# A change to a kernel

A Trainium2 kernel in raw Bass. Each change is traced through the code before it is run; then its result is given, and at the end why.

## The inputs

From the reference program:

~~~python
kernel_name = 'mk_adaln_d1_jaxref_r4_19ba95'
~~~

The reference program's inputs, by name, type and shape:

~~~text
L0_attn_u: float32 [2, 2048, 512]
L0_attn_W_in: float32 [2320, 512]
L0_attn_W_conv: float32 [1280, 1, 4]
L0_attn_b_conv: float32 [1280]
L0_attn_dt_bias: float32 [16]
L0_attn_A_log: float32 [16]
L0_attn_Dp: float32 [16]
L0_attn_norm_w: float32 [1024]
L0_attn_W_out: float32 [512, 1024]
L0_ffn_wq_gate: int32 [1408, 512]
L0_ffn_s_gate: float32 [1408]
L0_ffn_wq_up: int32 [1408, 512]
L0_ffn_s_up: float32 [1408]
L0_ffn_wq_down: int32 [512, 1408]
L0_ffn_s_down: float32 [512]
L0_c: float32 [2, 512]
L0_wmod: float32 [512, 3072]
~~~

## The kernel

This version passes the check below. Parts that the changes do not touch are left out, as marked.

~~~python
from contextlib import ExitStack
import concourse.bass as bass
from concourse import mybir
F32 = mybir.dt.float32
FR = mybir.dt.float32r
I32 = mybir.dt.int32
ALU = mybir.AluOpType
ACT = mybir.ActivationFunctionType
AX_X = mybir.AxisListType.X
P = 128
EPS = 1e-5
FLOOR = 0.25
# ... lines 13 to 20 left out
def wait(eng, sem, n, per, c):
    v = count(n, per, c)
    if v > 0:
        eng.wait_ge(sem, v)
# ... lines 25 to 28 left out
def column_halves(nc, out, lhsT, rhs):
    for i in (0, P // 2):
        s = slice(i, i + P // 2)
        mm = nc.tensor.matmul(out[s, :], lhsT[:, s], rhs, start=True, stop=True, tile_position=(0, i))
    return mm
def spread_gate(nc, dve, out, cols, done):
    nc.vector.tensor_copy(out, cols.unsqueeze(2).broadcast_to([P, out.shape[1], P])).then_inc(done, 1)
class Setup:
    ROWS = 3
    GROUP = 32
    def __init__(self, nc, T, A, sem):
        self.nc, self.T, self.A = nc, T, A
        KD = T.D // P
        Z, X0 = T.DI - T.ZQ, T.DI + T.H
        self.c_in, self.param_in, self.row_in, self.wout_in = (
            sem(s) for s in ("c_in", "param_in", "row_in", "wout_in"))
        self.mod_in = [[sem(f"mod_in{s}_{half}") for half in range(2)] for s in range(6)]
        self.silu_c_done, self.mod_done, self.mod_read, self.cols_done, self.cols_read = (
            sem(s) for s in ("silu_c_done", "mod_done", "mod_read", "cols_done", "cols_read"))
        self.gate_step, self.spread_done, self.rows_done, self.rows_read = (
            sem(s) for s in ("gate_step", "spread_done", "rows_done", "rows_read"))
        self.param_turned, self.param_read = sem("param_turned"), sem("param_read")
        self.win_high, self.win_low, self.const_step = sem("win_high"), sem("win_low"), sem("const_step")
        self.a_done, self.a_ready, self.wout_scaled = sem("a_done"), sem("a_ready"), sem("wout_scaled")
        self.wout_high, self.wout_low = sem("wout_high"), sem("wout_low")
        self.wide_cleared, self.pick_done = sem("wide_cleared"), sem("pick_done")
# ... lines 55 to 62 left out
        self.win_in = [sem(f"win_in{i}") for i in range(len(self.stage))]
        half = lambda t, h: t[:, h * 2 * T.D:(h + 1) * 2 * T.D].rearrange("p (k n) -> p k n", n=T.D)
        both = lambda t: [half(flat(t), h) for h in range(2)]
# ... lines 66 to 68 left out
        self.mod_rows = [flat(A.zdt[1])[:, 0:T.D], A.XD[:, 0:T.D]]
# ... lines 70 to 72 left out
        self.wo_stage = [A.ob[:], A.xr[:], A.S[0][:, 0:T.D], A.S[1][:, 0:T.D], A.S[1][:, T.D:2 * T.D],
                         A.yt[:, 0:T.D], A.yt[:, T.D:2 * T.D]]
# ... lines 75 to 77 left out
        T, A = self.T, self.A
# ... lines 79 to 88 left out
    def sync(self, sp, load_x):
        nc, T, A = self.nc, self.T, self.A
        KF = len(self.wo_stage)
        w_mod = T.wmod.rearrange("(k p) (s n) -> s p k n", p=P, s=6)
        w_in = T.winT.rearrange("(k p) n -> p k n", p=P)
        def section(s):
            for half in range(2):
                k = slice(2 * half, 2 * half + 2)
# ... lines 97 to 124 left out
        nc, T, A = self.nc, self.T, self.A
# ... lines 126 to 172 left out
    def read_gate_row(self, act, b):
        act.wait_ge(self.rows_done, b + 1)
        self.nc.scalar.activation(self.T.gate_row[b][:], self.A.psum[5 + b][:], ACT.Copy).then_inc(self.rows_read, 1)
    def wout_hi(self, act):
        A = self.A
        act.wait_ge(self.wout_in, 16 * (len(self.wo_stage) + 1))
        for k, w in enumerate(self.wo_stage):
            self.nc.scalar.activation(A.Wohi[:, k, :], w, ACT.Identity, scale=A.normw[:, k:k + 1]) \
                .then_inc(self.wout_high, 1)
    def wout_scale(self, act):
        A, KF = self.A, len(self.wo_stage)
# ... lines 184 to 188 left out
    def wout_lo(self, dve, k):
        A, w = self.A, self.wo_stage[k]
        dve.wait_ge(self.wout_high, k + 1)
        self.nc.vector.scalar_tensor_tensor(A.Wolo[:, k, :], w, A.normw[:, k:k + 1],
                                            A.Wohi[:, k, :].bitcast(F32), ALU.mult, ALU.subtract) \
            .then_inc(self.wout_low, 1)
    def read_params(self, dve):
        nc, T, A = self.nc, self.T, self.A
# ... lines 197 to 202 left out
    def vector(self, dve, stats, norm, split_h):
        stats()
        dve.wait_ge(self.const_step, 6)
        self.nc.vector.tensor_reduce(self.A.pick[:], self.A.ident[:].rearrange("p (k j) -> p j k", j=self.GROUP)[:, 0:2, :],
                                     AX_X, ALU.add).then_inc(self.pick_done, 1)
# ... lines 208 to 214 left out
    def minus_A(self, dve):
        nc, A = self.nc, self.A
        dve.wait_ge(self.a_done, 1)
        nc.vector.tensor_scalar(A.negA[:], A.negA[:], -1.0, None, ALU.mult).then_inc(self.a_ready, 1)
        dve.wait_ge(self.a_ready, 1)
    def vectors(self, dve, s):
        i = (0, 1, 3, 4).index(s)
        dve.wait_ge(self.cols_done, s + 1)
        self.nc.vector.tensor_scalar(self.T.modc[:, i], self.cols[s], float(i % 2), None, ALU.add) \
            .then_inc(self.cols_read, 1)
    def gate(self, dve, s):
# ... lines 226 to 228 left out
        nc.vector.tensor_scalar(t[:], self.cols[s], 0.0, 2.0, ALU.is_ge, ALU.mult).then_inc(self.gate_step, 1)
        dve.wait_ge(self.gate_step, 4 * i + 1)
        nc.vector.tensor_scalar(t[:], t[:], -1.0, None, ALU.add).then_inc(self.gate_step, 1)
        dve.wait_ge(self.gate_step, 4 * i + 2)
        nc.vector.tensor_tensor(g[:], self.cols[s], t[:], ALU.mult).then_inc(self.gate_step, 1)
        dve.wait_ge(self.gate_step, 4 * i + 3)
        nc.vector.scalar_tensor_tensor(g[:], g[:], FLOOR, t[:], ALU.max, ALU.mult).then_inc(self.gate_step, 1)
# ... lines 236 to 240 left out
    def scale_gate(self, dve):
        T, A = self.T, self.A
        self.nc.vector.tensor_tensor(T.gate2c[:], T.gate2c[:], A.sdown.unsqueeze(2).broadcast_to([P, T.D // P, 2]),
                                     ALU.mult).then_inc(self.gate_step, 1)
# ... lines 245 to 253 left out
    def section(self, pe, s):
        KD = self.T.D // P
        if s >= 2:
            pe.wait_ge(self.mod_read, s - 1)
        for k in range(KD):
# ... lines 259 to 261 left out
            mm = self.nc.tensor.matmul(self.mod_bank[s][g:g + self.GROUP, :], self.wide_c[:, k, :], self.wm[s][k // 2][:, k % 2, :],
                                       start=True, stop=True, tile_position=(0, g))
        mm.then_inc(self.mod_done, 1)
    def turn_cols(self, pe, s):
# ... lines 266 to 273 left out
        for k in range(self.T.D // P):
            mm = self.nc.tensor.matmul(self.cols[s][:, k, :], self.mod_rows[s % 2][:, k * P:(k + 1) * P], A.pick[:],
                                       start=True, stop=True)
        mm.then_inc(self.cols_done, 1)
    def turn_params(self, pe):
        T, A = self.T, self.A
# ... lines 280 to 283 left out
        for k in range(4):
            mm = self.nc.tensor.transpose(self.turned[:, r + k * m:r + (k + 1) * m], w[:, k, :], A.ident[0:m, 0:m])
        mm.then_inc(self.param_turned, 1)
    def gate_rows(self, pe):
        A = self.A
        for b in range(2):
            pe.wait_ge(self.spread_done, b + 1)
            pe.wait_ge(self.mod_read, 5 + b)
            for k in range(self.T.D // P):
                mm = self.nc.tensor.matmul(A.psum[5 + b][:, k * P:(k + 1) * P], A.gsp[b][:, k, :], A.ident[:],
                                           start=True, stop=True)
            mm.then_inc(self.rows_done, 1)
def mixer_stage(nc, T, A, ff, ctx):
    D, DI, H, HD = T.D, T.DI, T.H, T.HD
    KD, KI = D // P, DI // P
    KF = KI - 1
    MX = T.CD // P
    SC, NC = T.SC, T.SC // P
    N = 2 * T.S // SC
    HH = H // 2
    W = HH * HD
# ... lines 305 to 307 left out
    ZQ = T.ZQ
    Z = DI - ZQ
    sem = lambda name: ctx.enter_context(nc.semaphore(name))
    setup = Setup(nc, T, A, sem)
    resid_in, cs_out = sem("resid_in"), sem("cs_out")
    wq_in, wq_out, widened, measured, top_step = (
        sem(s) for s in ("wq_in", "wq_out", "widened", "measured", "top_step"))
    ghi_done, glo_done = sem("ghi_done"), sem("glo_done")
    x_in, x1_out = ([sem(f"{s}{c}") for c in range(NC)] for s in ("x_in", "x1_out"))
    cs_in = [sem(f"cs_in{f}") for f in range(2)]
    cs_done, G_done = sem("cs_done"), sem("G_done")
    a_filled, a_emptied = sem("a_filled"), sem("a_emptied")
    t_filled, t_emptied = sem("t_filled"), sem("t_emptied")
    yoff_done, ydiag_done, state_done = sem("yoff_done"), sem("ydiag_done"), sem("state_done")
    silu_done, siluq_done, e3_done, edt_done, decay_done, sq_done = (
        sem(s) for s in ("silu_done", "siluq_done", "e3_done", "edt_done", "decay_done", "sq_done"))
    stats_step, normed, split, softplus_step, sums_step = (
        sem(s) for s in ("stats_step", "normed", "split", "softplus_step", "sums_step"))
    conv_even, conv_odd = sem("conv_even"), sem("conv_odd")
    tail_step, diff_done, G_masked, M_done, Xdec_done = (
        sem(s) for s in ("tail_step", "diff_done", "G_masked", "M_done", "Xdec_done"))
    yoff_read, ydiag_read, S_step = sem("yoff_read"), sem("ydiag_read"), sem("S_step")
    rstd_step, XD_done, y_summed, gate_z, gated, rs_step, out_step = (
        sem(s) for s in ("rstd_step", "XD_done", "y_summed", "gate_z", "gated", "rs_step", "out_step"))
# ... lines 332 to 383 left out
    def turns(prologue, first, turn):
        prologue()
        first()
# ... lines 387 to 410 left out
    def _(sp):
# ... lines 412 to 433 left out
        def load_resid(u, b, c):
# ... lines 435 to 440 left out
            sp.dma_start(A.xr[:], rows(x_d, 1 - b, u, c)).then_inc(resid_in, 16)
        def store_x1(u, b, c):
            wait(sp, out_step, u, 2 * NC, 2 * (c + 1))
            sp.dma_start(rows(x1_d, 1 - b, u, c), A.xr[:]).then_inc(x1_out[c], 16)
# ... lines 445 to 491 left out
    def _(pool):
        def rstd(n):
            for c in range(NC):
                wait(pool, stats_step, n, 2 * NC, 2 * (c + 1))
                wait(pool, normed, before(n), NC, c + 1)
                nc.gpsimd.tensor_scalar(A.rstd[:, c:c + 1], A.mv[c][:, 1:2], 1.0, EPS, ALU.mult, ALU.add) \
# ... lines 498 to 506 left out
        def times_D(n, u, c):
# ... lines 508 to 511 left out
            nc.gpsimd.tensor_tensor(A.XD[:].rearrange("p (h d) -> p h d", h=H),
                                    A.X[:].rearrange("p (h d) -> p h d", h=H),
                                    A.Drow[:].unsqueeze(2).broadcast_to([P, H, HD]), ALU.mult).then_inc(XD_done, 1)
        def inv_rms(n, u, c):
# ... lines 516 to 519 left out
            nc.gpsimd.tensor_scalar(A.rs[:, c:c + 1], A.ssq[:, c:c + 1], 1.0 / DI, EPS, ALU.mult, ALU.add) \
# ... lines 521 to 523 left out
        def residual(n, u, b, c):
            a_wait(pool, a_emptied, n, ("out", c), 1)
            nc.gpsimd.tensor_tensor(A.ob[:], A.ob[:], T.gate_row[1 - b][:], ALU.mult).then_inc(out_step, 1)
            wait(pool, out_step, u, 2 * NC, 2 * c + 1)
            wait(pool, resid_in, u, NC * 16, (c + 1) * 16)
            nc.gpsimd.tensor_tensor(A.xr[:], A.ob[:], A.xr[:], ALU.add).then_inc(out_step, 1)
# ... lines 530 to 545 left out
    def _(act):
        def evac_ln(n, b, turn_n):
            for j in range(2):
# ... lines 549 to 551 left out
                for q in range(2):
                    k = 2 * j + q
                    last = nc.scalar.activation(h32[:, k, :], ps[:, q * SC:(q + 1) * SC], ACT.Identity,
                                                bias=T.modc[:, 2 * (n == N), k, b:b + 1],
                                                scale=T.modc[:, 2 * (n == N) + 1, k, b:b + 1])
                last.then_inc(t_emptied, 1)
# ... lines 558 to 641 left out
        def exp_decay(u, c, f):
# ... lines 643 to 646 left out
            for h in range(HH):
                o = c * H + f * HH + h
                last = nc.scalar.activation(x[:, h, :], x[:, h, :], ACT.Relu, bias=A.s3[:, o:o + 1], scale=-1.0)
            last.then_inc(diff_done, 1)
# ... lines 651 to 659 left out
        def scale_out(n, u, c):
# ... lines 661 to 663 left out
            nc.scalar.activation(A.ob[:], ps[:], ACT.Identity, scale=A.rs[:, c:c + 1]).then_inc(a_emptied, 1)
        def first():
# ... lines 666 to 827 left out
        turns(lambda: setup.scalar(act, lambda: evac_ln(0, 0, -1)), first, turn)
# ... lines 829 to 831 left out
    def _(dve):
# ... lines 833 to 840 left out
        def norm(n, turn_n, c):
            wait(dve, rstd_step, n, 2 * NC, 2 * c + 2)
            nc.vector.tensor_scalar(A.xl[c][:], A.xl[c][:], A.mv[c][:, 0:1], A.rstd[:, c:c + 1],
                                    ALU.subtract, ALU.mult).then_inc(normed, 1)
        def split_h(n, turn_n, c):
# ... lines 846 to 849 left out
            s = slice(c * P, (c + 1) * P)
# ... lines 851 to 855 left out
        def conv(n, b, m, j):
# ... lines 857 to 863 left out
            nc.vector.scalar_tensor_tensor(A.xc[b][:, m, :], A.raw[:, m, j:j + SC], A.wconv[:, m, j:j + 1],
                                           A.xc[b][:, m, :], ALU.mult, ALU.add).then_inc(done, 1)
# ... lines 866 to 874 left out
        def dt_first(n, b):
            a_wait(dve, a_emptied, n, ("zdt", 1), 1)
            wait(dve, softplus_step, n, SP_STEPS, 0)
            nc.vector.tensor_tensor(sp0[:], A.zdt[b][:, :, ZQ:ZQ + H],
                                    A.dtb[:].unsqueeze(1).broadcast_to([P, NC, H]), ALU.add) \
                .then_inc(softplus_step, 1)
            wait(dve, softplus_step, n, SP_STEPS, 1)
            nc.vector.scalar_tensor_tensor(sp1[:], sp0[:], -1.0, sp0[:], ALU.mult, ALU.min) \
                .then_inc(softplus_step, 1)
        def softplus(n, s):
            if s == 0:
                wait(dve, edt_done, n, 1, 1)
                ins = nc.vector.tensor_scalar(sp2[:], sp1[:], 2.0, None, ALU.add)
# ... lines 888 to 891 left out
            elif s == 2:
                ins = nc.vector.tensor_tensor(sp3[:], sp1[:], sp2[:], ALU.mult)
            elif s == 3:
                ins = nc.vector.tensor_tensor(sp4[:], sp3[:], sp3[:], ALU.mult)
            elif s == 4:
                ins = nc.vector.tensor_scalar(sp5[:], sp4[:], 1.0 / 15.0, None, ALU.mult)
            elif 5 <= s <= 10:
                ins = nc.vector.scalar_tensor_tensor(sp5[:], sp5[:], 1.0 / (23 - 2 * s), sp4[:], ALU.add, ALU.mult)
            elif s == 11:
                ins = nc.vector.scalar_tensor_tensor(sp5[:], sp5[:], 1.0, sp3[:], ALU.add, ALU.mult)
            elif s == 12:
                ins = nc.vector.tensor_scalar(sp0[:], sp0[:], 0.0, None, ALU.max)
            elif s == 13:
                ins = nc.vector.scalar_tensor_tensor(sp5[:], sp5[:], 2.0, sp0[:], ALU.mult, ALU.add)
            elif s == 14:
                ins = nc.vector.tensor_tensor(A.a[:], sp5[:], A.negA[:].unsqueeze(1).broadcast_to([P, NC, H]),
                                              ALU.mult)
# ... lines 909 to 919 left out
        def mask_G(u):
            wait(dve, G_done, u, 1, 1)
            wait(dve, M_done, u, 2 * NC, 0)
            nc.vector.tensor_tensor(A.Gm[:], small[:, 0:NC * P].rearrange("p (c l) -> p c l", c=NC),
                                    A.triu[:].unsqueeze(1).broadcast_to([P, NC, P]), ALU.mult).then_inc(G_masked, 1)
        def scores(u, c, f):
# ... lines 926 to 929 left out
            nc.vector.tensor_tensor(x, x, A.Gm[:, c, :].unsqueeze(1).broadcast_to([P, HH, P]), ALU.mult) \
# ... lines 931 to 936 left out
        def decay_X(n, u, c):
# ... lines 938 to 944 left out
            nc.vector.tensor_tensor(A.X[:].rearrange("p (h d) -> p h d", h=H),
                                    A.X[:].rearrange("p (h d) -> p h d", h=H),
                                    A.e3[:, o:o + H].unsqueeze(2).broadcast_to([P, H, HD]),
                                    ALU.mult).then_inc(Xdec_done, 1)
# ... lines 949 to 954 left out
        def read_yoff(n, u, b, c, f):
# ... lines 956 to 961 left out
            nc.vector.tensor_tensor(heads(A.yt, f), yoff[:, 0:W].rearrange("p (h d) -> p h d", h=HH), e3(0, c, f),
                                    ALU.mult).then_inc(yoff_read, 1)
        def decay_S(u, b, c, f):
            if not final(u, c) and not fresh(u, c):
                wait_for(dve, yoff_done, yoff_count(u, 2 * c + f + 1))
                wait(dve, e3_done, u, 1, 1)
                nc.vector.tensor_tensor(heads(A.S[1 - b], f), heads(A.S[1 - b], f), e3(1, c, f),
                                        ALU.mult).then_inc(S_step, 1)
        def read_ydiag(n, u, c, f):
            wait(dve, ydiag_done, u, 2 * NC, 2 * c + f + 1)
            wait(dve, XD_done, u, NC, c + 1)
            nc.vector.tensor_tensor(A.XD[:, f * W:(f + 1) * W], ydiag_bank(n, f)[:, 0:W], A.XD[:, f * W:(f + 1) * W],
                                    ALU.add).then_inc(ydiag_read, 1)
        def gate(n, u, b, c):
# ... lines 976 to 979 left out
            else:
                y = A.yt
                wait_for(dve, yoff_read, yoff_count(u, 2 * c + 2))
                nc.vector.tensor_tensor(A.yt[:], A.yt[:], A.XD[:], ALU.add).then_inc(y_summed, 1)
                wait_for(dve, y_summed, summed_count(u, c + 1))
            a_wait(dve, a_emptied, u, ("z", 2 * c + 1), 1)
            nc.vector.tensor_tensor(A.yt[:, 0:Z], y[:, 0:Z], A.siluz[:, c, :], ALU.mult).then_inc(gate_z, 1)
            wait(dve, siluq_done, u, 1, 1)
            nc.vector.tensor_tensor(A.yt[:, Z:], y[:, Z:], A.zdt[1 - b][:, c, 0:ZQ], ALU.mult).then_inc(gated, 1)
            wait(dve, gate_z, u, NC, c + 1)
        def read_state(u, b, c, f):
# ... lines 991 to 996 left out
            else:
                wait_for(dve, S_step, S_count(u, 4 * c + 2))
                nc.vector.tensor_tensor(s, state[:, 0:W], s, ALU.add).then_inc(S_step, 1)
# ... lines 1000 to 1017 left out
        def first():
# ... lines 1019 to 1260 left out
        turns(prologue, first, turn)
# ... lines 1262 to 1264 left out
    def _(pe):
        def transpose_ln(n, turn_n):
            for j in range(2):
                ps = t_wait(pe, t_emptied, turn_n, ("ln", j), -1)
                for c in range(NC):
                    if j == 0:
                        wait(pe, normed, n, NC, c + 1)
                    for q in range(2):
                        k = 2 * j + q
                        mm = nc.tensor.transpose(ps[:, q * SC + c * P:q * SC + (c + 1) * P],
                                                 A.xl[c][:, k * P:(k + 1) * P], A.ident[:])
                mm.then_inc(t_filled, 1)
        def product(out, pairs, parts):
            last = len(pairs) * len(parts) - 1
            i = 0
            for wp, ap in parts:
                for lhs, rhs in pairs:
                    mm = nc.tensor.matmul(out, lhs(wp, ap), rhs(wp, ap), start=(i == 0), stop=(i == last))
                    i += 1
            return mm
        def project_zdt(n, c):
            wait(pe, split, n, 2 * NC, 2 * (c + 1))
            ps = a_wait(pe, a_emptied, n, ("zdt", c), -1)
            s = slice(c * P, (c + 1) * P)
            mm = product(ps[:, 0:ZQ + H],
                         [(lambda w, a, k=k: hT[a][:, k, s], lambda w, a, k=k: Win[w][:, k, Z:Z + ZQ + H])
                          for k in range(KD)], PARTS)
            mm.then_inc(a_filled, 1)
        def project_tile(n, m):
            ps = a_wait(pe, a_emptied, n, ("m", m), -1)
            o = X0 + m * P
            mm = product(ps[:, 0:SC],
                         [(lambda w, a, k=k: Win[w][:, k, o:o + P], lambda w, a, k=k: hT[a][:, k, :])
                          for k in range(KD)], PARTS)
            mm.then_inc(a_filled, 1)
        def project_z(n, j):
            ps = a_wait(pe, a_emptied, n, ("z", j), -1)
            c, f = divmod(j, 2)
            s = slice(c * P, (c + 1) * P)
            o, e = f * W, min((f + 1) * W, Z)
            mm = product(ps[:, 0:e - o],
                         [(lambda w, a, k=k: hT[a][:, k, s], lambda w, a, k=k: Win[w][:, k, o:e])
                          for k in range(KD)], PARTS)
            mm.then_inc(a_filled, 1)
        def scores_G(n, u, b):
            wait(pe, silu_done, u, MX, MX)
            wait(pe, sums_step, n, 3, 0)
            for c in range(NC):
                s = slice(c * P, (c + 1) * P)
                mm = nc.tensor.matmul(small[:, c * P:(c + 1) * P], A.xc[1 - b][:, MX - 2, s],
                                      A.xc[1 - b][:, MX - 1, s], start=True, stop=True)
            mm.then_inc(G_done, 1)
        def cumulate(n):
# ... lines 1318 to 1322 left out
            mm = nc.tensor.matmul(small[0:NC * H, 2 * P:3 * P], a, A.triu[:], start=True, stop=True)
            mm.then_inc(cs_done, 1)
# ... lines 1325 to 1329 left out
        def transpose_x(n, u, b, c):
            s = slice(c * P, (c + 1) * P)
            for f in range(2):
                wait(pe, silu_done, u, MX, 4 * f + 4)
                ps = t_wait(pe, t_emptied, n, ("x", c, f), -(n != N))
                for q in range(4):
                    mm = nc.tensor.transpose(ps[:, q * P:(q + 1) * P], A.xc[1 - b][:, 4 * f + q, s], A.ident[:])
                mm.then_inc(t_filled, 1)
        def transpose_B(n, u, b, c):
            s = slice(c * P, (c + 1) * P)
# ... lines 1340 to 1342 left out
        def y_off(u, b, c, f):
            if fresh(u, c):
                return
            s = slice(c * P, (c + 1) * P)
# ... lines 1347 to 1354 left out
        def y_diag(n, u, c, f):
# ... lines 1356 to 1365 left out
            for h in range(HH):
                g = f * HH + h
                mm = column_halves(nc, ps[:, h * HD:(h + 1) * HD], A.L[f][:, h, :],
                                   A.X[:, g * HD:(g + 1) * HD])
            mm.then_inc(ydiag_done, 1)
# ... lines 1371 to 1382 left out
        def transpose_g(n, u, c, f):
# ... lines 1384 to 1391 left out
            for q in range(4):
                k = 4 * f + q
                mm = nc.tensor.transpose(ps[:, q * P:(q + 1) * P], A.yt[:, k * P:(k + 1) * P], A.ident[:])
            mm.then_inc(t_filled, 1)
        def project_out(n, u, c):
# ... lines 1397 to 1418 left out
            for k in range(KI - KF):
                mm = nc.tensor.matmul(ps[:], A.gT[:, k, :], A.Wo[:, k, :], start=False, stop=(k == KI - KF - 1))
            mm.then_inc(a_filled, 1)
        def first():
# ... lines 1423 to 1498 left out
                cumulate(n)
            if bef:
                project_out(n, u, 0)
            if own:
                project_tile(n, 9)
            if bef:
                y_off(u, b, 1, 1)
                states(n, u, 1, 0)
            if own:
                project_z(n, 0)
                project_z(n, 1)
            if bef:
                transpose_g(n, u, 1, 0)
                transpose_g(n, u, 1, 1)
            if own:
                project_z(n, 2)
            if nxt:
                transpose_ln(after(n), n)
            if own:
                turn_flag(n)
                project_z(n, 3)
            if bef:
                project_out(n, u, 1)
                states(n, u, 1, 1)
        def drain(project):
            n, u, b = N, N - 1, 0
            scores_G(n, u, b)
            y_off(u, b, 0, 0)
            wait(pe, split, N, 2 * NC, 2 * NC)
            wait(pe, a_emptied, N, A_USES, -3)
            project(0, 0)
            wait(pe, a_emptied, N, A_USES, -2)
            wait(pe, G_masked, u, 1, 1)
            ff.rows(pe)
            transpose_x(n, u, b, 0)
            y_diag(n, u, 0, 0)
            transpose_B(n, u, b, 0)
            project(0, 1)
            y_off(u, b, 0, 1)
            y_diag(n, u, 0, 1)
            project(0, 2)
            project(0, 3)
            project(0, 4)
            states(n, u, 0, 0)
            states(n, u, 0, 1)
            transpose_x(n, u, b, 1)
            y_off(u, b, 1, 0)
            transpose_g(n, u, 0, 0)
            y_diag(n, u, 1, 0)
            transpose_g(n, u, 0, 1)
            project(0, 5)
            project_out(n, u, 0)
            y_off(u, b, 1, 1)
            y_diag(n, u, 1, 1)
            project(0, 6)
            project(0, 7)
            project(0, 8)
            transpose_g(n, u, 1, 0)
            project(0, 9)
            transpose_g(n, u, 1, 1)
            project_out(n, u, 1)
            project(0, 10)
        turns(lambda: setup.tensor(pe, lambda: transpose_ln(0, -1)), first, turn)
        ff.tensor(pe, drain, lambda: wait(pe, a_emptied, N, A_USES, 0))
class FeedForward:
    TURNS = [(0, 0, 256), (0, 256, 256)] + \
            [(b, t, 512) for t in range(0, 2048, 512) for b in (1, 0) if (b, t) != (0, 0)]
    HID_GROUPS = ((0, 1), (1, 3), (3, 7), (7, 11))
    DOWN_GROUPS = ((0, 5), (5, 11))
    def __init__(self, nc, T, B, sem):
        self.nc, self.T, self.B = nc, T, B
        self.KD, self.KH = T.D // P, T.HID // P
        self.N = len(self.TURNS)
        self.NC = [size // P for _, _, size in self.TURNS]
        self.first = [sum(self.NC[:t]) for t in range(self.N + 1)]
        self.uses = [[sum(n > c for n in self.NC[:t]) for c in range(4)] for t in range(self.N + 1)]
        self.resid_in = sem("ff_resid_in")
        self.x_in, self.out_sent = ([sem(f"{s}{c}") for c in range(4)] for s in ("ff_x_in", "ff_out_sent"))
        self.t_filled, self.t_emptied = sem("ff_t_filled"), sem("ff_t_emptied")
        self.gate_done, self.up_done, self.down_done, self.gate_read, self.hid_step = (
# ... lines 1579 to 1584 stand in the diff
        self.down_w_in = [sem(f"down_w_in{g}") for g in range(len(self.DOWN_GROUPS))]
        bank = B.psum
        self.gates, self.ups = (bank[0], bank[1]), (bank[3], bank[4])
        self.row_banks, self.tps, self.downs = (bank[1], bank[4]), (bank[2], bank[5]), (bank[6], bank[7])
        self.flag_bank = bank[4]
    def h(self, t, part, k):
        return (self.B.first_h[part][:, k, :] if t == 0 else
                (self.B.hThi, self.B.hTlo)[part][:, k, 0:self.TURNS[t][2]])
    def hidden_tile(self, t, part, m):
        B, KH = self.B, self.KH
        if t == 0:
            return B.hidhi[:, :, :].rearrange("p m s -> p (m s)")[:, (part * KH + m) * 256:(part * KH + m + 1) * 256]
        return (B.hidhi, B.hidlo)[part][:, m, 0:self.TURNS[t][2]]
    def rows_of(self, tensor, t, c):
        b, start, _ = self.TURNS[t]
        return tensor[b][start + c * P:start + (c + 1) * P, :]
    def load_weights(self, sp):
        T, B = self.T, self.B
        w_rows = T.wf.shape[0] // 3
        w_flat = [T.wf[j * w_rows:(j + 1) * w_rows, :].rearrange("a b -> (a b)") for j in range(3)]
        wg_d, wu_d = (w.rearrange("(k p n) -> p k n", p=P, n=T.HID) for w in w_flat[0:2])
        wd_d = w_flat[2].rearrange("(k p n) -> p k n", p=P, n=T.D)
        for g, (m0, m1) in enumerate(self.HID_GROUPS):
            s = slice(m0 * P, m1 * P)
            for w, src in ((B.Wg, wg_d), (B.Wu, wu_d)):
                sp.dma_start(w[:, :, s].bitcast(F32), src[:, :, s]).then_inc(self.hid_w_in[g], 16)
        for g, (m0, m1) in enumerate(self.DOWN_GROUPS):
            sp.dma_start(B.Wd[:, m0:m1, :].bitcast(F32), wd_d[:, m0:m1, :]).then_inc(self.down_w_in[g], 16)
    def load_x(self, sp, t):
        for c in range(self.NC[t]):
            wait(sp, self.t_filled, t - 2, self.KD, self.KD)
            sp.dma_start(self.B.xl[c][:], self.rows_of(self.T.x1, t, c)).then_inc(self.x_in[c], 16)
    def sync(self, sp):
        B, T = self.B, self.T
        for t in range(self.N):
            if 0 < t < self.N - 1:
                self.load_x(sp, t + 1)
            for c in range(self.NC[t]):
# ... lines 1623 to 1632 stand in the diff
        nc, B = self.nc, self.B
        for c in range(self.NC[t]):
            q = self.norm_base(t) + c
            wait(pool, self.stats_step, q, 2, 2)
            if t > 1:
                wait(pool, self.normed, self.norm_base(t), 1, 0)
            nc.gpsimd.tensor_scalar(B.rstd[:, c:c + 1], B.mv[c][:, 1:2], 1.0, EPS, ALU.mult, ALU.add) \
                .then_inc(self.rstd_step, 1)
            wait(pool, self.rstd_step, q, 2, 1)
            nc.gpsimd.tensor_tensor(B.rstd[:, c:c + 1], B.rstd[:, c:c + 1], self.T.neg_half[:], ALU.pow) \
                .then_inc(self.rstd_step, 1)
    def gpsimd(self, pool):
        nc, B = self.nc, self.B
        for t in range(self.N):
# ... lines 1647 to 1652 stand in the diff
    def silu_gate(self, act, t, m):
        B, q, size = self.B, self.KH * t + m, self.TURNS[t][2]
        wait(act, self.gate_done, q, 1, 1)
        wait(act, self.hid_step, q - 2, 3, 1)
        self.nc.scalar.activation(B.sg[m % 2][:, 0:size], self.gates[m % 2][:, 0:size], ACT.Silu,
                                  scale=self.T.sgate[:, m:m + 1]).then_inc(self.gate_read, 1)
    def evac_ln(self, act, t, tiles):
        T, B, KD = self.T, self.B, self.KD
        b, _, size = self.TURNS[t]
        for k in tiles:
            wait(act, self.t_filled, t - 1, KD, k + 1)
            if k == 0:
                wait(act, self.split, t - 1, 2 * KD, 0)
            self.nc.scalar.activation(B.h32[:, k, 0:size], self.tps[k % 2][:, 0:size], ACT.Identity,
                                      bias=T.modc[:, 2, k, b:b + 1], scale=T.modc[:, 3, k, b:b + 1]) \
                .then_inc(self.t_emptied, 1)
    def scalar(self, act):
        KD = self.KD
        self.evac_ln(act, 1, range(KD))
        for t in range(1, self.N):
            for m in range(self.KH):
                self.silu_gate(act, t, m)
                if t < self.N - 1 and m in self.ln_at(t):
                    self.evac_ln(act, t + 1, self.ln_at(t)[m])
    def ln_at(self, t):
        return {7: range(0, self.KD // 2), 8: range(self.KD // 2, self.KD)}
    def stats(self, dve, t, c):
        nc, B = self.nc, self.B
        q = self.norm_base(t) + c
        wait(dve, self.x_in[c], self.uses[t][c] - (c < self.NC[0]), 16, 16)
        if t > 1:
            wait(dve, self.rstd_step, self.norm_base(t), 2, 0)
            wait(dve, self.normed, self.norm_base(t), 1, 0)
        wait(dve, self.stats_step, self.norm_base(t), 2, 0)
        nc.vector.bn_stats(B.bst[c], B.xl[c][:]).then_inc(self.stats_step, 1)
        wait(dve, self.stats_step, q, 2, 1)
        nc.vector.bn_aggr(B.mv[c], B.bst[c]).then_inc(self.stats_step, 1)
    def norm(self, dve, t, c):
        B = self.B
        wait(dve, self.rstd_step, self.norm_base(t) + c, 2, 2)
        self.nc.vector.tensor_scalar(B.xl[c][:], B.xl[c][:], B.mv[c][:, 0:1], B.rstd[:, c:c + 1],
                                     ALU.subtract, ALU.mult).then_inc(self.normed, 1)
    def split_h(self, dve, t):
        nc, B, KD, size = self.nc, self.B, self.KD, self.TURNS[t][2]
        for k in range(KD):
            wait(dve, self.t_emptied, t - 1, KD, k + 1)
            if k == 0:
                wait(dve, self.up_done, t, self.KH, 0)
                wait(dve, self.split, t - 1, 2 * KD, 0)
            h32, hi, lo = B.h32[:, k, 0:size], self.h(t, 0, k), self.h(t, 1, k)
            nc.vector.tensor_copy(hi, h32).then_inc(self.split, 1)
            wait(dve, self.split, t - 1, 2 * KD, 2 * k + 1)
            nc.vector.tensor_tensor(lo, h32, hi.bitcast(F32), ALU.subtract).then_inc(self.split, 1)
    def hidden(self, dve, t, m):
        nc, B, q, size = self.nc, self.B, self.KH * t + m, self.TURNS[t][2]
        hi, lo, hid = self.hidden_tile(t, 0, m), self.hidden_tile(t, 1, m), B.hid[m % 2][:, 0:size]
        if t == 0 and m == 0:
            dve.wait_ge(self.rows_done, 2)
        wait(dve, self.gate_read, q, 1, 1)
        wait(dve, self.up_done, q, 1, 1)
        wait(dve, self.hid_step, q - 1, 3, 0)
        if m == 0:
            wait(dve, self.down_done, self.first[t], 1, 0)
        nc.vector.scalar_tensor_tensor(hid, self.ups[m % 2][:, 0:size], self.T.sup[:, m:m + 1], B.sg[m % 2][:, 0:size],
                                       ALU.mult, ALU.mult).then_inc(self.hid_step, 1)
        wait(dve, self.hid_step, q, 3, 1)
        nc.vector.tensor_copy(hi, hid).then_inc(self.hid_step, 1)
        wait(dve, self.hid_step, q, 3, 2)
        nc.vector.tensor_tensor(lo, hid, hi.bitcast(F32), ALU.subtract).then_inc(self.hid_step, 1)
    def vector_flag(self, dve):
        nc, B = self.nc, self.B
        dve.wait_ge(self.flag_turned, 1)
        nc.vector.tensor_reduce(B.top1[:], self.flag_bank[0:1, 3 * P:4 * P], AX_X, ALU.max).then_inc(self.flag_step, 1)
        dve.wait_ge(self.flag_step, 1)
        nc.vector.tensor_scalar(B.flag[:], B.top1[:], EXACT_SQUARE, None, ALU.is_gt).then_inc(self.flag_step, 1)
    def vector_spread(self, dve):
        for b in range(2):
            spread_gate(self.nc, dve, self.B.hid[b][:].rearrange("p (k j) -> p k j", k=self.KD),
                        self.T.gate2c[:, :, b], self.rows_spread)
    def read_rows(self, dve):
        for b in range(2):
            dve.wait_ge(self.rows_done, b + 1)
# ... lines 1735 to 1744 stand in the diff
        self.read_down(dve, 0, 1)
        for t in range(1, self.N):
            more = t < self.N - 1
            for m in range(self.KH):
                self.hidden(dve, t, m)
                if more and 1 <= m <= self.NC[t + 1]:
                    self.stats(dve, t + 1, m - 1)
                    if m == self.NC[t + 1]:
                        for c in range(self.NC[t + 1]):
                            self.norm(dve, t + 1, c)
            if more:
                self.split_h(dve, t + 1)
            for c in range(self.NC[t]):
                self.read_down(dve, t, c)
    def turn_flag(self, pe):
        self.nc.tensor.transpose(self.flag_bank[0:1, 3 * P:4 * P], self.T.wtop[:], self.B.ident[:]) \
            .then_inc(self.flag_turned, 1)
    def rows(self, pe):
        nc, B = self.nc, self.B
        for b in range(2):
            pe.wait_ge(self.rows_spread, b + 1)
            for k in range(self.KD):
                mm = nc.tensor.matmul(self.row_banks[b][:, k * P:(k + 1) * P], B.hid[b][:, k * P:(k + 1) * P], B.ident[:],
                                      start=True, stop=True)
            mm.then_inc(self.rows_done, 1)
    def transpose_ln(self, pe, t, tiles):
        nc, B = self.nc, self.B
        for k in tiles:
            wait(pe, self.t_emptied, t - 1, self.KD, k - 1)
            if k == 0:
                wait(pe, self.normed, self.norm_base(t) + self.NC[t], 1, 0)
            for c in range(self.NC[t]):
                mm = nc.tensor.transpose(self.tps[k % 2][:, c * P:(c + 1) * P], B.xl[c][:, k * P:(k + 1) * P], B.ident[:])
            mm.then_inc(self.t_filled, 1)
    def tensor(self, pe, drain, last_bank_free):
        pe.wait_ge(self.flag_step, 2)
        wide = pe.value_load(self.B.flag[0:1, 0:1], min_val=0, max_val=1)
        with pe.If(wide == 0):
            self.program(pe, FR, drain, last_bank_free)
        with pe.Else():
            self.program(pe, F32, drain, last_bank_free)
    def program(self, pe, dt, drain, last_bank_free):
        nc, B, KD, KH = self.nc, self.B, self.KD, self.KH
        def product(ps, W, t, m):
            for k in range(KD):
                for a in range(2):
                    mm = nc.tensor.matmul(ps[:, 0:self.TURNS[t][2]], W[:, k, m * P:(m + 1) * P].bitcast(dt),
                                          self.h(t, a, k).bitcast(dt),
                                          start=(k == 0 and a == 0), stop=(k == KD - 1 and a == 1))
            return mm
        def project(t, m):
            q = KH * t + m
            if t == 0:
                for g, (m0, m1) in enumerate(self.HID_GROUPS):
                    if m == m0:
                        pe.wait_ge(self.hid_w_in[g], 32)
                if m == 1:
                    pe.wait_ge(self.rows_read, 2)
            elif m == 0:
                wait(pe, self.split, t - 1, 2 * KD, 2 * KD)
            wait(pe, self.gate_read, q, 1, -1)
            product(self.gates[m % 2], B.Wg, t, m).then_inc(self.gate_done, 1)
            wait(pe, self.hid_step, q - 2, 3, 1)
            product(self.ups[m % 2], B.Wu, t, m).then_inc(self.up_done, 1)
# ... lines 1809 to 1821 stand in the diff
            pe.wait_ge(self.down_w_in[g], 16)
        down(0, 0)
        self.transpose_ln(pe, 1, range(2, KD))
        last_bank_free()
        down(0, 1)
        for t in range(1, self.N):
            for m in range(KH):
                project(t, m)
                if t < self.N - 1 and m in self.ln_at(t):
                    self.transpose_ln(pe, t + 1, self.ln_at(t)[m])
            for c in range(self.NC[t]):
                down(t, c)
def adaln_block(nc, T):
    T.D, T.DI, T.CD, T.H, T.HD, T.S, T.HID = 512, 1024, 1280, 16, 64, 2048, 1408
    T.NIN = T.DI + T.CD + T.H
    T.SC, T.SC2 = 256, 512
    T.ZQ = 256
    KD, KI, MX, KH = T.D // P, T.DI // P, T.CD // P, T.HID // P
    NC = T.SC // P
    T.x1 = nc.dram_tensor("x1_scratch", [2, T.S, T.D], F32, kind="Internal").ap()
    T.wf = nc.dram_tensor("widened_scratch", list(T.wq.shape), F32, kind="Internal").ap()
    T.cs_d = nc.dram_tensor("sums_scratch", [NC, T.H, P], F32, kind="Internal").ap()
    with ExitStack() as outer:
        def sb(ctx, name, shape, dt=F32):
            return ctx.enter_context(nc.sbuf_tensor(name, shape, dt))
        psum = [outer.enter_context(nc.psum_tensor(f"bank{i}", [P, 512], F32)) for i in range(8)]
        T.modc = sb(outer, "modc", [P, 4, KD, 2])
        T.neg_half = sb(outer, "neg_half", [P, 1])
        T.gate2c, T.wtop = sb(outer, "gate2_cols", [P, KD, 2]), sb(outer, "wtop", [P, 1])
        T.params = sb(outer, "params", [P, MX + KI + 2 * KH + KD])
        T.sgate, T.sup = T.params[:, MX + KI:MX + KI + KH], T.params[:, MX + KI + KH:MX + KI + 2 * KH]
        ident = sb(outer, "ident", [P, P])
        B_bst, B_mv = sb(outer, "ff_bn_stats", [P, 6 * 4]), sb(outer, "ff_mean_var", [P, 2 * 4])
        B_rstd, B_top1 = sb(outer, "ff_rstd", [P, 4]), sb(outer, "top1", [1, 1])
        B_flag = sb(outer, "wide_flag", [1, 1], I32)
        T.gate_row = [sb(outer, f"gate_row{b}", [P, T.D]) for b in range(2)]
        with ExitStack() as ctx:
            A = Tensors()
            A.psum, A.ident = psum, ident
            A.Whi, A.Wlo = sb(ctx, "W_in_high", [P, KD, T.NIN], FR), sb(ctx, "W_in_low", [P, KD, T.NIN], FR)
            A.raw = sb(ctx, "conv_in", [P, MX, 3 + T.SC])
            xc0, S0 = sb(ctx, "xBC0", [P, MX, T.SC]), sb(ctx, "state0", [P, T.DI])
            zdt0 = sb(ctx, "z_dt0", [P, NC, T.ZQ + T.H])
            A.xl = [sb(ctx, f"x_tile{c}", [P, T.D]) for c in range(NC)]
            A.wst = sb(ctx, "wq_rows", [P, 512])
            A.triu, A.ones = sb(ctx, "triu", [P, P]), sb(ctx, "ones", [P, P])
            KF = KI - 1
            A.Wohi, A.Wolo = (sb(ctx, s, [P, KF, T.D], FR) for s in ("W_out_high", "W_out_low"))
            A.Wo = sb(ctx, "W_out", [P, KI - KF, T.D])
            A.cT, A.pick = sb(ctx, "cT", [P, KD, 2]), sb(ctx, "pick", [P, 2])
            A.wconv, A.bconv = sb(ctx, "wconv", [P, MX, 4]), T.params[:, 0:MX]
            A.normw, A.sdown = T.params[:, MX:MX + KI], T.params[:, MX + KI + 2 * KH:MX + KI + 2 * KH + KD]
            A.gate1c = sb(ctx, "gate1_cols", [P, KD, 2])
            A.gtmp = [sb(ctx, f"gate_sign{i}", [P, KD, 2]) for i in range(2)]
            A.wsq = sb(ctx, "wq_squares", [P, T.wq.shape[0] // P])
            A.dtb, A.negA, A.Drow = sb(ctx, "dt_bias", [P, T.H]), sb(ctx, "negA", [P, T.H]), sb(ctx, "Drow", [P, T.H])
            A.xr = sb(ctx, "x_resid", [P, T.D])
            A.ob = sb(ctx, "branch", [P, T.D])
            A.bst = [sb(ctx, f"bn_stats{c}", [P, 6]) for c in range(NC)]
            A.mv = [sb(ctx, f"mean_var{c}", [P, 2]) for c in range(NC)]
            A.rstd, A.rs, A.ssq = (sb(ctx, s, [P, NC]) for s in ("rstd", "inv_rms", "square_sum"))
            A.tail = [sb(ctx, f"conv_tail{b}", [P, MX, 3]) for b in range(2)]
            A.xc = [xc0, sb(ctx, "xBC1", [P, MX, T.SC])]
            A.siluz = sb(ctx, "silu_z", [P, NC, T.DI - T.ZQ])
            A.zdt = [zdt0, sb(ctx, "z_dt1", [P, NC, T.ZQ + T.H])]
            A.sp = [sb(ctx, f"softplus{j}", [P, NC, T.H]) for j in range(6)]
            A.a = sb(ctx, "dtA", [P, NC, T.H])
            A.s3, A.e3 = sb(ctx, "sums", [P, 3 * NC * T.H]), sb(ctx, "exp_sums", [P, 3 * NC * T.H])
            A.csT = sb(ctx, "sumsT", [NC * T.H, P])
            A.decay = sb(ctx, "decay", [P, T.H, P])
            A.L = [A.decay[:, f * T.H // 2:(f + 1) * T.H // 2, :] for f in range(2)]
            A.Gm = sb(ctx, "G_masked", [P, NC, P])
            A.X, A.XD = sb(ctx, "X", [P, T.DI]), sb(ctx, "X_D", [P, T.DI])
            A.Btok = sb(ctx, "B_rows", [P, P])
            A.yt = sb(ctx, "y", [P, T.DI])
            A.gThi, A.gTlo = (sb(ctx, s, [P, KF, P], FR) for s in ("gT_high", "gT_low"))
            A.gT = sb(ctx, "gT", [P, KI - KF, P])
            A.S = [S0, sb(ctx, "state1", [P, T.DI])]
            A.gsp = [A.X[:, b * T.D:(b + 1) * T.D].rearrange("p (k j) -> p k j", k=KD) for b in range(2)]
            A.hThi, A.hTlo = sb(ctx, "h_high", [P, KD, T.SC], FR), sb(ctx, "h_low", [P, KD, T.SC], FR)
        with ExitStack() as ctx:
# ... lines 1903 to 1906 left out
            B.Wd = sb(ctx, "W_down", [P, KH, T.D], FR)
            B.sg = [sb(ctx, f"silu_gate{j}", [P, T.SC2]) for j in range(2)]
            B.hid = [sb(ctx, f"hidden{j}", [P, T.SC2]) for j in range(2)]
            B.gate_row = [sb(ctx, f"gate2_row{b}", [P, T.D]) for b in range(2)]
            B.hidhi = sb(ctx, "hidden_high", [P, KH, T.SC2], FR)
            B.xl = [sb(ctx, f"ff_x_tile{c}", [P, T.D]) for c in range(2)]
            B.hidlo = sb(ctx, "hidden_low", [P, KH, T.SC2], FR)
            B.xl += [sb(ctx, f"ff_x_tile{c}", [P, T.D]) for c in range(2, NC2)]
            B.ob = [sb(ctx, f"ff_branch{c}", [P, T.D]) for c in range(2)]
            B.xr = [sb(ctx, f"ff_x_resid{c}", [P, T.D]) for c in range(NC2)]
# ... lines 1917 to 1935 left out
    T = Tensors()
    T.x = put("x", inputs["L0_attn_u"])
# ... lines 1938 to 1940 left out
    T.winT = put("W_inT", np.concatenate([w_in[:, :di], w_in[:, -h:], w_in[:, di:-h]], axis=1))
    T.woutT = put("W_outT", np.asarray(inputs["L0_attn_W_out"]).T)
    T.wconv = put("W_conv", inputs["L0_attn_W_conv"])
    T.bconv = put("b_conv", inputs["L0_attn_b_conv"])
    T.dtb = put("dt_bias_in", inputs["L0_attn_dt_bias"])
    T.alog = put("A_log", inputs["L0_attn_A_log"])
    T.Dp = put("Dp", inputs["L0_attn_Dp"])
    T.normw = put("norm_w", inputs["L0_attn_norm_w"])
    wq = [np.ascontiguousarray(np.asarray(inputs[f"L0_ffn_wq_{w}"]).T).reshape(-1, 512) for w in ("gate", "up", "down")]
    T.wq = put("wqT", np.concatenate(wq, axis=0))
    T.sgate_in = put("s_gate", inputs["L0_ffn_s_gate"])
    T.sup_in = put("s_up", inputs["L0_ffn_s_up"])
    T.sdown = put("s_down", inputs["L0_ffn_s_down"])
    T.cT = put("cT_in", np.asarray(inputs["L0_c"]).T)
    T.wmod = put("w_mod", inputs["L0_wmod"])
    T.out = nc.dram_tensor("out", inputs["L0_attn_u"].shape, F32, kind="ExternalOutput").ap()
# ... lines 1957 to 1959 left out
~~~

## The check

Each version is built for the chip and then run in the instruction-level simulator with its race detector on. The run must end, and the outputs must be finite and agree with the reference within bounds. A version can fail by a data race, a semaphore race, a deadlock, NaN or inf, wrong values, a read of memory that it has not written, or a refusal by the build. The simulator fills memory that was never written with NaN and refuses most reads of bytes that still belong to an earlier tile.

## Change 1, to the kernel above

~~~diff
--- before.py
+++ after.py
@@ -1579,6 +1579,7 @@
             sem(s) for s in ("gate_done", "up_done", "down_done", "gate_read", "hid_step"))
         self.stats_step, self.rstd_step, self.normed, self.split, self.down_read, self.summed = (
             sem(s) for s in ("ff_stats_step", "ff_rstd_step", "ff_normed", "ff_split", "down_read", "summed"))
+        self.last_summed = sem("last_summed")
         self.flag_step, self.flag_turned = sem("flag_step"), sem("flag_turned")
         self.rows_spread, self.rows_done, self.rows_read = sem("ff_rows_spread"), sem("ff_rows_done"), sem("ff_rows_read")
         self.hid_w_in = [sem(f"hid_w_in{g}") for g in range(len(self.HID_GROUPS))]
@@ -1623,10 +1624,19 @@
                 wait(sp, self.out_sent[c], self.uses[t][c], 16, 0)
                 sp.dma_start(B.xr[c][:], self.rows_of(T.x1, t, c)).then_inc(self.resid_in, 16)
             for c in range(self.NC[t]):
-                wait(sp, self.summed, self.first[t] + c, 1, 1)
-                sp.dma_start(self.rows_of(T.out, t, c), B.xr[c][:]).then_inc(self.out_sent[c], 16)
+                for h, s in enumerate(self.pieces(t, c)):
+                    if self.last(t, c):
+                        sp.wait_ge(self.last_summed, h + 1)
+                    else:
+                        wait(sp, self.summed, self.first[t] + c, 1, 1)
+                    sp.dma_start(self.rows_of(T.out, t, c)[:, s], B.xr[c][:, s]).then_inc(self.out_sent[c], 16)
         for c in range(4):
-            wait(sp, self.out_sent[c], self.uses[self.N][c], 16, 0)
+            wait(sp, self.out_sent[c], self.uses[self.N][c] + len(self.pieces(self.N - 1, c)) - 1, 16, 0)
+    def last(self, t, c):
+        return t == self.N - 1 and c == self.NC[t] - 1
+    def pieces(self, t, c):
+        D = self.T.D
+        return (slice(0, D // 2), slice(D // 2, D)) if self.last(t, c) else (slice(0, D),)
     def norm_base(self, t):
         return self.first[t] - self.NC[0]
     def rstd(self, pool, t):
@@ -1647,6 +1657,8 @@
             if 0 < t < self.N - 1:
                 self.rstd(pool, t + 1)
             for c in range(self.NC[t]):
+                if self.last(t, c):
+                    continue
                 wait(pool, self.down_read, self.first[t] + c, 1, 1)
                 wait(pool, self.resid_in, self.first[t + 1], 16, 0)
                 nc.gpsimd.tensor_tensor(B.xr[c][:], B.ob[c % 2][:], B.xr[c][:], ALU.add).then_inc(self.summed, 1)
@@ -1735,10 +1747,16 @@
             self.nc.vector.tensor_copy(self.B.gate_row[b][:], self.row_banks[b][:]).then_inc(self.rows_read, 1)
     def read_down(self, dve, t, c):
         B = self.B
-        wait(dve, self.down_done, self.first[t] + c, 1, 1)
-        wait(dve, self.summed, self.first[t] + c, 1, -1)
-        self.nc.vector.tensor_tensor(B.ob[c % 2][:], self.downs[c % 2][:], B.gate_row[self.TURNS[t][0]][:], ALU.mult) \
-            .then_inc(self.down_read, 1)
+        for h, s in enumerate(self.pieces(t, c)):
+            wait(dve, self.down_done, self.first[t] + c, 1, h + 1)
+            wait(dve, self.summed, self.first[t] + c, 1, -1)
+            self.nc.vector.tensor_tensor(B.ob[c % 2][:, s], self.downs[(c + h) % 2][:, s],
+                                         B.gate_row[self.TURNS[t][0]][:, s], ALU.mult).then_inc(self.down_read, 1)
+            if self.last(t, c):
+                wait(dve, self.down_read, self.first[t] + c, 1, h + 1)
+                wait(dve, self.resid_in, self.first[t + 1], 16, 0)
+                self.nc.vector.tensor_tensor(B.xr[c][:, s], B.ob[c % 2][:, s], B.xr[c][:, s], ALU.add) \
+                    .then_inc(self.last_summed, 1)
     def vector(self, dve):
         self.read_down(dve, 0, 0)
         self.split_h(dve, 1)
@@ -1809,13 +1827,17 @@
         def down(t, c):
             wait(pe, self.down_read, self.first[t] + c, 1, -1)
             s = slice(c * P, (c + 1) * P)
-            for m in range(KH):
-                if c == 0:
-                    wait(pe, self.hid_step, KH * t + m, 3, 3)
-                for a in range(2):
-                    mm = nc.tensor.matmul(self.downs[c % 2][:], self.hidden_tile(t, a, m)[:, s].bitcast(dt),
-                                          B.Wd[:, m, :].bitcast(dt), start=(m == 0 and a == 0), stop=(m == KH - 1 and a == 1))
-            mm.then_inc(self.down_done, 1)
+            for h, d in enumerate(self.pieces(t, c)):
+                if h:
+                    wait(pe, self.down_read, self.first[t] + c, 1, 0)
+                for m in range(KH):
+                    if c == 0:
+                        wait(pe, self.hid_step, KH * t + m, 3, 3)
+                    for a in range(2):
+                        mm = nc.tensor.matmul(self.downs[(c + h) % 2][:, d], self.hidden_tile(t, a, m)[:, s].bitcast(dt),
+                                              B.Wd[:, m, d].bitcast(dt), start=(m == 0 and a == 0),
+                                              stop=(m == KH - 1 and a == 1))
+                mm.then_inc(self.down_done, 1)
         drain(project)
         self.transpose_ln(pe, 1, range(0, 2))
         for g in range(len(self.DOWN_GROUPS)):
~~~

### Trace

1. Hunks in order.
- `__init__`: a new semaphore `last_summed`.
- `sync`: the output store of each chunk loops over `pieces(t, c)`. The last chunk waits on `last_summed`, and each store reads `B.xr[c][:, s]`. The closing wait on `out_sent[c]` gains `len(pieces) - 1`.
- `last` and `pieces`: new methods; two column halves for the last chunk, one full slice otherwise.
- `gpsimd`: skips the residual add of the last chunk.
- `read_down`: loops over pieces, reads `downs[(c + h) % 2]`, and for the last chunk does the residual add on VectorE.
- `down`: PE loops over pieces, writes column range `d` of `downs[(c + h) % 2]`, and increments `down_done` once per piece.

2. Constants. `TURNS` has two turns of 256 and seven of 512, since (0, 0) is excluded, so N = 9. NC = [2, 2, 4, 4, 4, 4, 4, 4, 4], and `first` = [0, 2, 4, 8, 12, 16, 20, 24, 28, 32]. `last` is true only at t=8, c=3, where first[t]+c = 31. `uses[9]` = [9, 9, 7, 7]. The body of `count` is left out. Its visible uses, such as `wait(..., q, 3, 2)`, read as n*per + c, and that reading is used below.

3. Ordinary chunks, t=0, c=0. `pieces` gives one slice 0:512 with h=0. PE waits for `down_read` at -1, so no wait, writes `downs[0][:, 0:512]`, and `down_done` becomes 1. VectorE waits for 1, writes `ob[0][:, 0:512]`, and `down_read` becomes 1. Pool waits for 1. Middle chunk t=4, c=2: index 14; PE waits for 13, VectorE for `down_done` 15 and `summed` 13, all as before. The `if h` wait is not emitted for h=0. These chunks are unchanged.

4. PE on the last chunk. `wait(pe, self.down_read, 31, 1, -1)` needs 30, meaning chunk 29 (c=1) has been read out of `downs[1]`. With h=0, bank index (3+0)%2 = 1, columns 0:256, and `down_done` goes from 31 to 32. With h=1, `wait(pe, self.down_read, 31, 1, 0)` needs 31. Does that cover bank `downs[0]`? Its last reader is `read_down` of chunk 30 (c=2), whose increment takes `down_read` from 30 to 31. The bank is therefore free before its columns 256:512 are written.

5. Could PE and VectorE meet in one bank, given that the Trainium skill's PSUM page makes a collision out of disjoint columns too? In the h=0 product PE writes `downs[1]` while VectorE may still read `downs[0]` for chunk 30. In the h=1 product PE writes `downs[0]` while VectorE reads `downs[1]`. The two pieces lie in different banks (6 and 7), so no access overlaps a bank.

6. Accumulation. Each piece has its own `start=(m == 0 and a == 0)` and its stop at m=10, a=1. The start clears the bits of a whole bank, but no other group is open in that bank: chunk 29 had finished and been read out of `downs[1]`, and chunk 30 out of `downs[0]`. Shapes: stationary `hidden_tile[:, 384:512]` is 128 by 128, moving `B.Wd[:, m, d]` is 128 by 256, and the output is 256 fp32 columns, half a bank. The `hid_step` wait is only for c == 0. PE passed it for m=10 in `down(8, 0)`, earlier in the same program, so the hidden tiles are complete.

7. VectorE on the last chunk. At h=0, `down_done` needs 32, and only the first piece's last matmul supplies it. At h=1, it needs 33, from the second piece. PE needs `down_read` 31 for the second piece, which exists before VectorE enters this chunk. Hence there is no cycle.

8. Is `ob[1]` free? `wait(dve, self.summed, 31, 1, -1)` needs 30. Pool's increments are one per chunk in order, so 30 means chunks 0 to 29 were added; chunk 29 was the last Pool reader of `ob[1]`. Pool still makes 31 increments in all. Chunk 30 uses `ob[0]` and `xr[2]`, disjoint from VectorE's `ob[1]` and `xr[3]`.

9. The new add. A VectorE read after its own write needs a wait or an explicit drain between them, and `wait(dve, self.down_read, 31, 1, h + 1)` gives 32 and then 33. The counter is 31 before, 32 after the first multiply and 33 after the second, so each wait asks for exactly its own producer. Operands: `xr[3]` and `ob[1]` are SBUF fp32 from partition 0, so the quadrants agree. The multiply has one PSUM input and one SBUF input, which is legal.

10. Who writes `xr[3]`? The SP load with `resid_in`. `wait(dve, self.resid_in, 32, 16, 0)` needs 512. There are 32 residual loads in total, so 512 is the full count and no partial completion can meet it. In `sync`, the four loads of t=8 stand before the stores of t=8, so the stores do not block them. The load itself waits for `out_sent[3]` at 6*16 = 96, which covers the previous store out of `xr[3]`.

11. Stores. For chunk 31, SP waits for `last_summed` 1, then sends `xr[3][:, 0:256]`; it waits for 2, then sends `[:, 256:512]`. Does the first store overlap the second add? It reads bytes 0 to 1023 of the row, while the add writes 1024 to 2047. In DRAM the two stores name disjoint columns. Both sides have 128 rows with 1 KiB runs, so the access patterns are legal.

12. Final count. `out_sent[3]` gets six earlier stores and two halves: 8*16 = 128. The closing wait is (7 + 2 - 1)*16 = 128. Two stores share the semaphore in flight, which the Trainium skill's DMA page warns about for partial waits; here the only later wait is for the complete total. For c = 0, 1, 2 the extra is 0, giving 144, 144 and 112, which match uses 9, 9 and 7.

13. Left-over waits. Does anybody expect `summed` 32? Only the SP store of chunk 31 did, and that branch now uses `last_summed`. Pool's `continue` drops its wait for `down_read` 32 along with the add. `hidden` waits for `down_done` at `first[t]`, at most 28, before the extra increments. Both `If` and `Else` versions of the PE program use the same `down`, so the counts agree on either branch.

14. Names and space. `last` and `pieces` do not clash with the printed attributes, and `self.T.D` is set before use. No buffer is added. The printed semaphores come to fewer than the 256 on the core, of which some are reserved, some left-out lines aside. The arithmetic is the same multiply and fp32 add per element.

15. Weighing. No fault was found. The riskiest new access is PE's write into `downs[0][:, 256:512]`, closed by `wait(pe, self.down_read, self.first[t] + c, 1, 0)`. Next is VectorE's in-place add on `xr[3]`, closed by the `resid_in` wait for 512. The remaining doubt is the unseen `count` given c=2 with per=1, and how the detector treats interleaved DRAM rows. The forecast is a pass.

Verdict before the run: it passes the check (chance of passing: 93 in 100).

### Result

The version passed the check. It also gave the right result on a Trainium2 chip.

## Why change 1 passed

A near version failed with a data race:

~~~text
PsumBankConflict: PSUM bank conflict (core 0): DVE READ(bank7) and the earlier PE WRITE(bank7) both use PSUM bank 7, partitions 0-31, and nothing orders them: the earlier instruction is PE instruction #8209 and engine DVE is only synchronized with PE instructions through #8189.
Prior Instruction I-20789 :  PE Matmult out=[dt.float32@bank7_set+256:[[512, 128], [1, 256]]] in=[dt.float32r@W_down_set+4864:[[5632, 128], [1, 256]], dt.float32r@hidden_low_set+4992:[[5632, 128], [1, 128]]] start_tensor_calc=False stop_tensor_calc=False tile_size=(128, 128) tile_position=(0, 0) 
[cut]
~~~

From that version to this one (the hunks that bear on the fault; one other is left out):

~~~diff
--- before.py
+++ after.py
@@ -1580,4 +1580,5 @@
         self.stats_step, self.rstd_step, self.normed, self.split, self.down_read, self.summed = (
             sem(s) for s in ("ff_stats_step", "ff_rstd_step", "ff_normed", "ff_split", "down_read", "summed"))
+        self.last_summed = sem("last_summed")
         self.flag_step, self.flag_turned = sem("flag_step"), sem("flag_turned")
         self.rows_spread, self.rows_done, self.rows_read = sem("ff_rows_spread"), sem("ff_rows_done"), sem("ff_rows_read")
@@ -1625,5 +1626,8 @@
             for c in range(self.NC[t]):
                 for h, s in enumerate(self.pieces(t, c)):
-                    wait(sp, self.summed, self.first[t] + c, 1, h + 1)
+                    if self.last(t, c):
+                        sp.wait_ge(self.last_summed, h + 1)
+                    else:
+                        wait(sp, self.summed, self.first[t] + c, 1, 1)
                     sp.dma_start(self.rows_of(T.out, t, c)[:, s], B.xr[c][:, s]).then_inc(self.out_sent[c], 16)
         for c in range(4):
@@ -1753,5 +1757,5 @@
                 wait(dve, self.resid_in, self.first[t + 1], 16, 0)
                 self.nc.vector.tensor_tensor(B.xr[c][:, s], B.ob[c % 2][:, s], B.xr[c][:, s], ALU.add) \
-                    .then_inc(self.summed, 1)
+                    .then_inc(self.last_summed, 1)
     def vector(self, dve):
         self.read_down(dve, 0, 0)
@@ -1824,10 +1828,12 @@
             wait(pe, self.down_read, self.first[t] + c, 1, -1)
             s = slice(c * P, (c + 1) * P)
-            for d in self.pieces(t, c):
+            for h, d in enumerate(self.pieces(t, c)):
+                if h:
+                    wait(pe, self.down_read, self.first[t] + c, 1, 0)
                 for m in range(KH):
                     if c == 0:
                         wait(pe, self.hid_step, KH * t + m, 3, 3)
                     for a in range(2):
-                        mm = nc.tensor.matmul(self.downs[c % 2][:, d], self.hidden_tile(t, a, m)[:, s].bitcast(dt),
+                        mm = nc.tensor.matmul(self.downs[(c + h) % 2][:, d], self.hidden_tile(t, a, m)[:, s].bitcast(dt),
                                               B.Wd[:, m, d].bitcast(dt), start=(m == 0 and a == 0),
                                               stop=(m == KH - 1 and a == 1))
~~~

The last chunk is split into column halves so that VectorE can drain the first half while PE computes the second. PSUM is the easy place to break this. The skill page on PSUM says that two engines on one bank and quadrant collide even on disjoint columns.

Here t=8, c=3, so `self.downs[(c + h) % 2]` gives `downs[1]` (bank 7) for h=0 and `downs[0]` (bank 6) for h=1, in both `down` and `read_down`. The new `wait(pe, self.down_read, self.first[t] + c, 1, 0)` asks for 31, so VectorE has read chunk 30 out of bank 6 before PE writes there.

In `down`, the near version used `self.downs[c % 2]` for both halves. Its message names a PE write at `bank7_set+256`, #8209, against a DVE read of bank 7 ordered only through #8189. A half is 22 matmuls. The operand offsets 4864 = 9*512 + 256 in `W_down` and 4992 = 9*512 + 384 in `hidden_low` give m=9, a=1, so #8209 is the 20th of the second half. That makes #8189 likely the last matmul of the first half, and the read likely that of the first half; its columns are not printed.

The near version also let VectorE increment `summed` alongside the other chunks' adds. `last_summed` gives the two final stores a counter that only VectorE raises. No message shows what the shared counter would have done, so that part is not run.

The trace in hindsight. Steps 4 and 5 decided it: halves in banks 7 and 6, with `down_read` at 31 freeing bank 6. Steps 7 to 9 and 12 recount correctly: `down_done` 32 and 33, `down_read` 32 and 33, `out_sent[3]` 128. The trace leaned on the left-out body of `count`, read as n*per + c. The pass fits that reading, and also settles the doubt about the interleaved DRAM rows of the two half stores. The trace did not ask why `last_summed` is separate from `summed`. The chip run gave the right result.

To carry over. When one PSUM result is split so that one engine drains a half while PE computes the next, check that the halves lie in different banks (or at least in different quadrants), and that PE waits for the last reader of the second half's bank and quadrant; disjoint columns of one bank and quadrant do not suffice.
